# A change to a kernel

A Trainium2 kernel in raw Bass. Each change is traced through the code before it is run; then its result is given, and at the end why.

## The inputs

From the reference program:

~~~python
kernel_name = 'mk_adj_ffn_d1_adj_r2_59a5ae'
_drawn_inputs = setup_inputs
def setup_inputs(seed: int=0):
    np.random.seed(seed)
    _w = jnp.asarray
    def _rec_inputs():
        import jax
        import jax.numpy as jnp
        _gk = jax.random.key(seed)
        x = 7.22e-05 + 1 * jax.random.normal(jax.random.fold_in(_gk, 1), (32, 256, 256), jnp.float32)
        _a = jax.random.bernoulli(jax.random.fold_in(_gk, 2), 0.0625, (256, 256))
        _af = _a.astype(jnp.float32)
        adj = _af
        return (x, adj)
    x, adj = _rec_inputs()
    def _L0_gnn_setup():
        import jax, jax.numpy as jnp
        import numpy as np
        B, N, D = (8, 1024, 256)
        key = jax.random.key(seed)
        k1, k2, k3, k4, k5 = jax.random.split(key, 5)
        neuron_states = jax.random.normal(k1, (B, N, D), dtype=jnp.float32)
        adjacency = jax.random.randint(k2, (N, N), 0, 2).astype(jnp.float32)
        scale = 1.0 / np.sqrt(D)
        Wq = jax.random.normal(k3, (D, D), dtype=jnp.float32) * scale
        Wk = jax.random.normal(k4, (D, D), dtype=jnp.float32) * scale
        Wv = jax.random.normal(k5, (D, D), dtype=jnp.float32) * scale
        return {'neuron_states': neuron_states, 'adjacency': adjacency, 'Wq': Wq, 'Wk': Wk, 'Wv': Wv}
    _L0_gnn_all = _L0_gnn_setup()
    _L0_gnn_in = {k: v for k, v in _L0_gnn_all.items() if k in ('Wq', 'Wk', 'Wv')}
    del _L0_gnn_all
    def _L0_ffn_setup():
        import jax, jax.numpy as jnp
        import numpy as np
        D_MODEL = 256
        NUM_EXPERTS = 8
        TOP_K = 2
        FFN_MULT = 2
        HIDDEN = FFN_MULT * D_MODEL
        BATCH, SEQ = (4, 1024)
        key = jax.random.key(seed)
        k_x, k_g, k_bg, k_w1, k_w3, k_w2 = jax.random.split(key, 6)
        sd = 1.0 / np.sqrt(D_MODEL).astype(np.float32)
        sh = 1.0 / np.sqrt(HIDDEN).astype(np.float32)
        return {'x': jax.random.normal(k_x, (BATCH, SEQ, D_MODEL), dtype=jnp.float32), 'Wg': jax.random.normal(k_g, (D_MODEL, NUM_EXPERTS), dtype=jnp.float32) * sd, 'bg': jax.random.normal(k_bg, (NUM_EXPERTS,), dtype=jnp.float32) * 0.01, 'W1': jax.random.normal(k_w1, (NUM_EXPERTS, D_MODEL, HIDDEN), dtype=jnp.float32) * sd, 'W3': jax.random.normal(k_w3, (NUM_EXPERTS, D_MODEL, HIDDEN), dtype=jnp.float32) * sd, 'W2': jax.random.normal(k_w2, (NUM_EXPERTS, HIDDEN, D_MODEL), dtype=jnp.float32) * sh}
    _L0_ffn_all = _L0_ffn_setup()
    _L0_ffn_in = {k: v for k, v in _L0_ffn_all.items() if k in ('Wg', 'bg', 'W1', 'W3', 'W2')}
    del _L0_ffn_all
    return {'x': x, 'adj': adj, 'L0_gnn_Wq': _L0_gnn_in['Wq'], 'L0_gnn_Wk': _L0_gnn_in['Wk'], 'L0_gnn_Wv': _L0_gnn_in['Wv'], 'L0_ffn_Wg': _L0_ffn_in['Wg'], 'L0_ffn_bg': _L0_ffn_in['bg'], 'L0_ffn_W1': _L0_ffn_in['W1'], 'L0_ffn_W3': _L0_ffn_in['W3'], 'L0_ffn_W2': _L0_ffn_in['W2']}
def setup_inputs(seed=0):
    import zlib
    import numpy as np
    out = dict(_drawn_inputs(seed))
    spreads = {}
    factors = {'L0_ffn_bg': 2.983}
    for name, (base, spread) in spreads.items():
        noise = np.random.default_rng([zlib.crc32(name.encode()), seed]).standard_normal(out[name].shape)
        drawn = base * np.exp(spread * noise) if base else spread * noise
        out[name] = jnp.asarray(drawn.astype(out[name].dtype))
    for name, factor in factors.items():
        out[name] = (out[name] * factor).astype(out[name].dtype)
    return out
~~~

## The kernel

This version passes the check below. Parts that the changes do not touch are left out, as marked.

~~~python
from contextlib import ExitStack
import concourse.bass as bass
from concourse import mybir
ALU = mybir.AluOpType
ACT = mybir.ActivationFunctionType
F32 = mybir.dt.float32
F32R = mybir.dt.float32r
BF16 = mybir.dt.bfloat16
I32 = mybir.dt.int32
U32 = mybir.dt.uint32
AX_X = mybir.AxisListType.X
P = 128
EPS = 1e-5
TOP_K = 2
UNROLL = 4
class Index:
    def __init__(self, base, i=None, unroll=1):
        self.base, self.i, self.unroll = base, i, unroll
    def __add__(self, n):
        return Index(self.base + n, self.i, self.unroll)
    def __sub__(self, n):
        return self + (-n)
    def value(self, scale=1, plus=0):
        if self.i is None:
            return scale * self.base + plus
        return self.i * (scale * self.unroll) + (scale * self.base + plus)
    def before(self, ring=1):
        if self.i is None:
            return self.base // ring
        return self.i * (self.unroll // ring) + self.base // ring
    def place(self, ring):
        return self.base % ring
    def within(self, n):
        return self.i is not None or 0 <= self.base < n
def steps(eng, first, last, rolled_first, rolled_last, unroll, body):
    for k in range(first, rolled_first):
        body(Index(k))
    count = (rolled_last - rolled_first + 1) // unroll
    with eng.Fori(0, count) as i:
        for u in range(unroll):
            body(Index(rolled_first + u, i, unroll))
    for k in range(rolled_first + count * unroll, last + 1):
        body(Index(k))
def wait(eng, sem, count):
    if isinstance(count, int) and count <= 0:
        return
    eng.wait_ge(sem, count)
def hold(eng, held):
    eng.sem_inc(held, 1)
def graph_and_experts(nc, x, adj, w_q, w_k, w_v, w_gate, b_gate, w_1, w_3, w_2, out):
    BATCHES, NODES, D = x.shape
    EXPERTS, _, HID = w_1.shape
    TOKENS = BATCHES * NODES
    NT = NODES // P
    DC = D // P
    HC = HID // P
    TILES = TOKENS // P
    SLOTS = (TOP_K * TOKENS + EXPERTS * (P - 1)) // P
    ROWS = EXPERTS * TILES + (SLOTS - TOP_K * TILES)
    SPARE = ROWS * P
    TABLE = SPARE + P
    assert DC == NT == 2 and HID <= 512 and SLOTS > P and TABLE % P == 0
    S2 = SLOTS - P
    WEIGHTS = DC * HID
    assert WEIGHTS == HC * D
    ctx = ExitStack()
    with ctx:
        def sb(name, shape, dt=F32):
            return ctx.enter_context(nc.sbuf_tensor(name, shape, dt))
        def sem(name):
            return ctx.enter_context(nc.semaphore(name))
        def sems(name, n):
            return [sem(f"{name}{i}") for i in range(n)]
        bank = [ctx.enter_context(nc.psum_tensor(f"bank{i}", [P, 512], F32)) for i in range(8)]
        tables = [nc.dram_tensor(f"table{j}", (TABLE, 2), F32, kind="Internal").ap() for j in range(TOP_K * NT)]
        tokens_dram = nc.dram_tensor("tokens", (TOKENS + P, D), F32, kind="Internal").ap()
        ALIGN = 32
        first_byte = -(-nc.sbuf_base // ALIGN) * ALIGN
        class Area:
            def __init__(self, start, size):
                self.at, self.end = start, start + size
            def __call__(self, name, shape, dt=F32):
                n = mybir.dt.size(dt)
                for m in shape[1:]:
                    n *= m
                t = nc.alloc_sbuf_tensor_at(name, shape, dt, offset=self.at)
                self.at += -(-n // ALIGN) * ALIGN
                assert self.at <= self.end, (name, self.at - self.end)
                return t
        UP = EXPERTS * DC * HID * 4
        DOWN = EXPERTS * HC * D * 4
        LAST = DOWN // EXPERTS
        SLOT = (2 * D + 2 * DC * P + HID + 2 * HC * P + 2 * D) * 4
        up_area = Area(first_byte, 4 * UP)
        down_at = up_area.end
        slot_at = down_at + 2 * DOWN
        keep = Area(slot_at + SLOT, nc.sbuf_usable_end - slot_at - SLOT)
        def weights(name, area, n):
            hi = area(f"{name}_hi", [P, n], F32R)
            at = area.at
            lo = area(f"{name}_lo", [P, n], F32R)
            raw = Area(at, n * 4)(f"{name}_raw", [P, n])
            return hi, lo, raw
# ... lines 104 to 106 left out
        area = Area(slot_at, SLOT)
# ... lines 108 to 111 left out
        ht_hi = area("ht_hi", [P, HC, P], F32R)
        late_at = area.at
        ht_lo = area("ht_lo", [P, HC, P], F32R)
        y = area("y", [P, 2, D])
        area = Area(slot_at, late_at - slot_at)
        by_slot1 = area("by_slot1", [P, TOP_K * NT, P, 2])
        by_slot2 = area("by_slot2", [S2, TOP_K * NT, P, 2])
        area = Area(late_at, slot_at + SLOT - late_at)
        id_sum = area("id_sum", [P, SLOTS])
        is_pad = area("is_pad", [P, SLOTS])
        slot_free = area("slot_free", [1, SLOTS])
        expert_f = area("expert_f", [1, SLOTS])
        area = Area(slot_at, late_at - slot_at)
        zero_rows = area("zero_rows", [P, D])
        blank = area("blank", [P, TABLE // P, 2])
        ER = 4
        ident = keep("ident", [P, P])
        ids = keep("ids", [P, SLOTS], U32)
        gates = keep("gates", [P, SLOTS])
        weights_at = keep("weights_at", [1, SLOTS], I32)
        gather_id = keep("gather_id", [P, 2], U32)
        scatter_id = keep("scatter_id", [P, 2], U32)
        first_free = keep("first_free", [P, EXPERTS])
        start_row = keep("start_row", [P, EXPERTS])
        entry = keep("entry", [P, ER, TOP_K, NT, 2])
        row_u = keep("row_u", [P, ER, TOP_K * NT], U32)
        pad_id = keep("pad_id", [P, 1])
        slot_no = keep("slot_no", [P, 2])
        all_ones = keep("all_ones", [P, EXPERTS])
        count_i = keep("count_i", [P, EXPERTS], I32)
        slots_i = keep("slots_i", [P, EXPERTS], I32)
        slots_of = keep("slots_of", [P, EXPERTS])
        slots_end = keep("slots_end", [P, EXPERTS])
# ... lines 145 to 148 left out
        table_row_u = keep("table_row_u", [P, 2], U32)
        XR = 4
# ... lines 151 to 160 left out
        area = Area(down_at + DOWN, DOWN - LAST)
# ... lines 162 to 184 left out
        area = Area(down_at + DOWN - LAST, LAST)
        xn2 = area("xn2", [P, 2, NT, D])
        area = Area(down_at + 2 * DOWN - LAST, LAST)
# ... lines 188 to 190 left out
        before = area("before", [P, P], BF16)
        ones = area("ones", [P, P], BF16)
        token_no = area("token_no", [P, TILES])
# ... lines 194 to 220 left out
        iotas_made = sem("iotas_made")
        zeros_made = sem("zeros_made")
        consts_made = sem("consts_made")
        blank_made = sem("blank_made")
        blank_stored = sem("blank_stored")
# ... lines 226 to 251 left out
        normsq_ready = sem("normsq_ready")
# ... lines 253 to 263 left out
        xn2t_ready = sem("xn2t_ready")
        logit_done = sem("logit_done")
        logit_ready = sem("logit_ready")
# ... lines 267 to 273 left out
        rank_ready = sem("rank_ready")
# ... lines 275 to 278 left out
        gate_ready = sem("gate_ready")
        id_ready = sem("id_ready")
        entries_stored = sems("entries_stored", TOP_K * NT)
        plan = sem("plan")
        tablerow_ready = sem("tablerow_ready")
        experts_ready = sem("experts_ready")
        byslot1_loaded = sem("byslot1_loaded")
        byslot2_loaded = sem("byslot2_loaded")
        byslot_done = sem("byslot_done")
        ids_ready = sem("ids_ready")
        gates_ready = sem("gates_ready")
        gid_ready = sem("gid_ready")
        sid_ready = sem("sid_ready")
        xg_loaded = sems("xg_loaded", 2)
# ... lines 293 to 310 left out
        xn2t_ps = bank[5][:, :].rearrange("p (c n) -> p c n", c=DC)
        norm_ps = bank[6][:, 0:NT]
        RE = NT * EXPERTS
        logit_ps = bank[7][:, 0:RE].rearrange("p (t e) -> p t e", t=NT)
        rank_ps = bank[6][:, 64:64 + RE].rearrange("p (t e) -> p t e", t=NT)
        count_ps = bank[6][:, 64 + RE:64 + RE + EXPERTS]
        byslot1_ps = bank[7][:, 128:128 + 2 * P].rearrange("p (c s) -> p c s", c=2)
        byslot2_ps = bank[6][:, 128:128 + 2 * S2].rearrange("p (c s) -> p c s", c=2)
        up1_ps, up3_ps = bank[0], bank[1]
        ht_ps = bank[2][:, :].rearrange("p (c n) -> p c n", c=HC)
        xgt_ps = bank[3][:, 0:DC * P].rearrange("p (c n) -> p c n", c=DC)
        down_ps = bank[4][:, 0:D]
        x_rows = x.rearrange("b (t p) d -> (b t) p d", p=P)
        out_rows = out.rearrange("(r p) d -> r p d", p=P)
        token_rows = tokens_dram.rearrange("(r p) d -> r p d", p=P)
        def batch_rows(rows, b):
            return rows[bass.ds(b.value(NT), NT), :, :].rearrange("t p d -> p t d")
        LAG = 6
        G_ROLL = (LAG + 2, LAG + 1 + (BATCHES - LAG - 3) // UNROLL * UNROLL)
# ... lines 330 to 333 left out
        assert not any(G_ROLL[0] <= k <= G_ROLL[1] for k in pieces)
        def up_piece(n, *of):
            e, which = n // 2, n % 2
            return [pair[which][:, e * DC * HID:(e + 1) * DC * HID] for pair in of]
        def down_piece(e, *of):
            return [t[:, e * HC * D:(e + 1) * HC * D] for t in of]
        down_loads = {BATCHES + 2: range(0, 2), BATCHES + 3: range(2, 5), BATCHES + 4: range(5, EXPERTS - 1)}
        down_splits = {BATCHES + 4: range(0, 3), BATCHES + 5: range(3, EXPERTS - 1)}
        def graph_steps(eng, body):
            steps(eng, 0, BATCHES - 1 + LAG, *G_ROLL, UNROLL, body)
        E_ROLL = (3, 3 + (SLOTS - 4) // UNROLL * UNROLL - 1)
        def expert_steps(eng, body):
            steps(eng, 0, SLOTS, *E_ROLL, UNROLL, body)
        block = ctx.enter_context(nc.Block())
        @block.sync
        def _(sp):
            def load_x(b):
                sp.dma_start(x_in[:, b.place(XR)], batch_rows(x_rows, b)).then_inc(x_loaded[b.place(XR)], 16)
            load_x(Index(0))
            for w, to in ((w_q, wq_sb), (w_k, wk_sb), (w_v, wv_sb)):
                sp.dma_start(to[:, :, :], w.rearrange("(c p) d -> p c d", p=P)).then_inc(graph_w_loaded, 16)
            sp.dma_start(adj_sb[:, :, :], adj.rearrange("(t p) n -> p t n", p=P)).then_inc(adj_loaded, 16)
            for b in range(1, XR):
                load_x(Index(b))
            sp.dma_start(wg_sb[:, :, :], w_gate.rearrange("(c p) e -> p c e", p=P)).then_inc(gate_w_loaded, 16)
            sp.dma_start(bg_sb[:, :], b_gate.partition_broadcast(P)).then_inc(gate_w_loaded, 16)
            sp.wait_ge(zeros_made, 1)
            sp.dma_start(token_rows[TILES], zero_rows[:, :]).then_inc(spare_stored, 16)
            sp.dma_start(out_rows[TILES], zero_rows[:, :]).then_inc(spare_stored, 16)
            sp.wait_ge(blank_made, 1)
            for table in tables:
                sp.dma_start(table.rearrange("(p j) c -> p j c", p=P), blank[:, :, :]).then_inc(blank_stored, 16)
            def load_down(e):
                (to,) = down_piece(e, w2_raw)
                sp.dma_start(to.rearrange("p (c n) -> p c n", c=HC),
                             w_2[e].rearrange("(c p) n -> p c n", p=P)).then_inc(down_loaded[e], 16)
            def step(k):
                b = k - 3
                if b.within(BATCHES):
                    wait(sp, x1_ready, b.value(NT, NT))
                    sp.dma_start(batch_rows(out_rows, b), x1[:, b.place(2)]).then_inc(x1_stored[b.place(2)], 16)
                nxt = k + 1
                if nxt.within(BATCHES) and (nxt.i is not None or nxt.base >= XR):
                    load_x(nxt)
                if k.i is None:
                    for e in down_loads.get(k.base, []):
                        if e == 0:
                            sp.wait_ge(rel_done, BATCHES)
                        load_down(e)
                if b.within(BATCHES):
                    wait(sp, xn2_ready, b.value(NT, NT))
                    sp.dma_start(batch_rows(token_rows, b), xn2[:, b.place(2)]).then_inc(xn2_stored[b.place(2)], 16)
            graph_steps(sp, step)
            sp.wait_ge(rowu_ready, BATCHES)
            sp.wait_ge(id_ready, BATCHES * TOP_K)
            sp.wait_ge(gate_ready, BATCHES * TOP_K)
            load_down(EXPERTS - 1)
        @block.gpsimd
        def _(pool):
            pool.memset(ident[:, :], 0.0).then_inc(ident_zero, 1)
            pool.memset(before[:, :], 1.0).then_inc(ident_zero, 1)
            pool.wait_ge(ident_zero, 2)
# ... lines 396 to 413 left out
            pool.iota(pad_id[:, :], [[0, 1]], base=TOKENS + 1, channel_multiplier=1,
                      allow_small_or_imprecise_dtypes=True).then_inc(iotas_made, 1)
            def store_entries(c, kk):
                q = c.place(ER)
                for t in range(NT):
                    j = kk * NT + t
                    wait(pool, entries_stored[j], c.value(16))
                    hold(pool, held_pool)
                    pool.indirect_dma_start(
                        tables[j][:, :], bass.IndirectOffsetOnAxis(row_u[:, q, j:j + 1], 0),
                        entry[:, q, kk, t, :], None).then_inc(entries_stored[j], 16)
            def step(k):
                b = k - 3
                if b.within(BATCHES):
                    wait(pool, normsq_ready, b.value(1, 1))
                    wait(pool, x1_ready, b.value(NT))
                    pool.tensor_tensor(norm_inv[:, :], norm_sq[:, :], half[:, :], ALU.pow).then_inc(norminv_ready, 1)
                if k.within(BATCHES):
                    if k.i is None and k.base == 0:
                        pool.wait_ge(iotas_made, 8)
                    wait(pool, var1_ready, k.value(1, 1))
                    wait(pool, xn_ready, (k - 1).value(NT))
                    pool.tensor_tensor(rstd1[:, k.place(2)], var1[:, k.place(2)], half[:, :],
                                       ALU.pow).then_inc(rstd1_ready, 1)
                c = k - 6
                if c.within(BATCHES):
                    wait(pool, id_ready, c.value(TOP_K, TOP_K))
                    wait(pool, gate_ready, c.value(TOP_K, TOP_K))
                    wait(pool, rowu_ready, c.value(1, 1))
                    if c.i is None and c.base == 0:
                        pool.wait_ge(blank_stored, 16 * len(tables))
                    store_entries(c, 0)
                if b.within(BATCHES):
                    wait(pool, var2_ready, b.value(1, 1))
                    wait(pool, xn2_ready, b.value(NT))
                    pool.tensor_tensor(rstd2[:, :], var2[:, :], half[:, :], ALU.pow).then_inc(rstd2_ready, 1)
                r = k - 5
                if r.within(BATCHES):
                    for stored in entries_stored:
                        wait(pool, stored, (r - ER + 1).value(16))
                    for kk in range(TOP_K):
                        pool.tensor_copy(entry[:, r.place(ER), kk, :, 0], token_no[:, bass.ds(r.value(NT), NT)]) \
                            .then_inc(id_ready, 1)
                if c.within(BATCHES):
                    store_entries(c, 1)
            graph_steps(pool, step)
            pool.wait_ge(tablerow_ready, 1)
            pool.wait_ge(blank_stored, 16 * len(tables))
            for n, to, loaded in ((P, by_slot1, byslot1_loaded), (S2, by_slot2, byslot2_loaded)):
                at = table_row_u[0:n, 0:1] if n == P else table_row_u[0:n, 1:2]
                for j, table in enumerate(tables):
                    pool.wait_ge(entries_stored[j], 16 * BATCHES)
                    pool.indirect_dma_start(to[:, j].rearrange("s p c -> s (p c)"), None,
                                            table.rearrange("(r p) c -> r (p c)", p=P),
                                            bass.IndirectOffsetOnAxis(at, 0)).then_inc(loaded, 16)
            for q in range(2):
                pool.wait_ge(xn2_stored[q], BATCHES // 2 * 16)
                pool.wait_ge(x1_stored[q], BATCHES // 2 * 16)
            pool.wait_ge(spare_stored, 32)
            pool.wait_ge(ids_ready, 1)
            pool.wait_ge(byslot_done, 2)
            def gather(s):
                q = s.place(2)
                wait(pool, xgt_done, (s - 1).value())
                pool.tensor_copy(gather_id[:, q:q + 1], ids[:, bass.ds(s.value(), 1)]).then_inc(gid_ready, 1)
                wait(pool, gid_ready, s.value(1, 1))
                hold(pool, held_pool)
                pool.indirect_dma_start(xg[:, q, :], None, tokens_dram[:, :],
                                        bass.IndirectOffsetOnAxis(gather_id[:, q:q + 1], 0)) \
                    .then_inc(xg_loaded[q], 16)
            def add(s):
                q = s.place(2)
                wait(pool, y_added, (s - 1).value(16))
                pool.tensor_copy(scatter_id[:, q:q + 1], ids[:, bass.ds(s.value(), 1)]).then_inc(sid_ready, 1)
                wait(pool, sid_ready, s.value(1, 1))
                wait(pool, y_added, s.value(16))
                wait(pool, y_ready, s.value(1, 1))
                hold(pool, held_pool)
                pool.indirect_dma_start(out[:, :], bass.IndirectOffsetOnAxis(scatter_id[:, q:q + 1], 0),
                                        y[:, q, :], None, compute_op=ALU.add).then_inc(y_added, 16)
            gather(Index(0))
            gather(Index(1))
            pool.wait_ge(ids_ready, 2)
            def expert_step(s):
                if (s + 2).within(SLOTS):
                    gather(s + 2)
                if (s - 1).within(SLOTS):
                    add(s - 1)
            steps(pool, 0, SLOTS, 3, 3 + (SLOTS - 4) // 2 * 2 - 1, 2, expert_step)
            pool.wait_ge(y_added, 16 * SLOTS)
        @block.scalar
        def _(act):
# ... lines 506 to 510 left out
            act.wait_ge(a_done, 1)
            act.copy(at_hi[:, :, :], g_ps).then_inc(a_hi_ready, 1)
            act.wait_ge(wvt_done, 1)
            act.copy(wvt_hi[:, :, :], v_ps).then_inc(wvt_hi_ready, 1)
            def split_down(e):
                hi, raw = down_piece(e, w2_hi, w2_raw)
                act.wait_ge(down_loaded[e], 16)
                if e == 0:
                    for q in range(2):
                        act.wait_ge(x1_stored[q], BATCHES // 2 * 16)
                if e == EXPERTS - 1:
                    for q in range(2):
                        act.wait_ge(xn2_stored[q], BATCHES // 2 * 16)
                    act.wait_ge(xn2t_done, BATCHES)
                act.copy(hi, raw).then_inc(down_hi_ready, 1)
            def step(k):
                b = k - 1
                if b.within(BATCHES):
                    wait(act, xnt_done, b.value(1, 1))
                    wait(act, rel_done, (b - 1).value())
                    act.copy(xnt_hi[:, b.place(2)], xnt_ps).then_inc(xnthi_ready, 1)
                m = k - 2
                if m.within(BATCHES):
                    wait(act, g_done, m.value(1, 1))
                    wait(act, rel_done, m.value())
                    act.copy(g_hi[:, :, :], g_ps).then_inc(ghi_ready, 1)
                    wait(act, v_done, m.value(1, 1))
                    wait(act, mix_done, m.value())
                    act.copy(v[:, :, :], v_ps).then_inc(v_ready, 1)
                b = k - 4
                if b.within(BATCHES):
                    wait(act, xn2t_done, b.value(1, 1))
                    wait(act, logit_done, b.value())
                    act.copy(xn2_t[:, :, :], xn2t_ps).then_inc(xn2t_ready, 1)
                r = k - 5
                if r.within(BATCHES):
                    wait(act, margin_ready, r.value(1, 1))
                    wait(act, id_ready, r.value(TOP_K, TOP_K))
                    for kk, sign in ((0, 1.0), (1, -1.0)):
                        act.activation(entry[:, r.place(ER), kk, :, 1], margin[:, :], ACT.Sigmoid,
# ... lines 551 to 571 left out
                if k.i is None:
                    for n in pieces.get(k.base, []):
                        hi, raw = up_piece(n, (w1_hi, w3_hi), (w1_raw, w3_raw))
                        act.wait_ge(up_loaded[n], 16)
                        act.copy(hi, raw).then_inc(up_hi_ready, 1)
                    for e in down_splits.get(k.base, []):
                        split_down(e)
            graph_steps(act, step)
            split_down(EXPERTS - 1)
            act.wait_ge(byslot_done, 1)
            act.copy(gates[:, 0:P], byslot1_ps[:, 1, :]).then_inc(gates_ready, 1)
            def transposed(s):
                wait(act, xgt_done, s.value(1, 1))
                act.copy(xgt_hi[:, :, :], xgt_ps).then_inc(xgthi_ready, 1)
            act.wait_ge(byslot_done, 2)
            act.copy(gates[:, P:SLOTS], byslot2_ps[:, 1, :]).then_inc(gates_ready, 1)
            act.wait_ge(gates_ready, 2)
            transposed(Index(0))
            def expert_step(s):
                d = s - 1
                if d.within(SLOTS):
                    wait(act, ht_done, d.value(1, 1))
                    wait(act, down_done, d.value())
                    act.copy(ht_hi[:, :, :], ht_ps).then_inc(hthi_ready, 1)
                if s.within(SLOTS):
                    wait(act, up1_done, s.value(1, 1))
                    wait(act, ht_done, s.value())
                    act.activation(h[:, :], up1_ps[:, :], ACT.Silu).then_inc(silu_ready, 1)
                if (s + 1).within(SLOTS):
                    transposed(s + 1)
                if d.within(SLOTS):
                    wait(act, down_done, d.value(1, 1))
                    wait(act, y_added, (d - 1).value(16))
                    act.activation(y[:, d.place(2), :], down_ps, ACT.Copy,
                                   scale=gates[:, bass.ds(d.value(), 1)]).then_inc(y_ready, 1)
            expert_steps(act, expert_step)
        @block.vector
        def _(dve):
            dve.memset(ones[:, :], 1.0).then_inc(consts_made, 1)
            dve.memset(ones_col[:, :], 1.0).then_inc(consts_made, 1)
            dve.memset(all_ones[:, :], 1.0).then_inc(consts_made, 1)
            dve.memset(blank[:, :, :], 0.0).then_inc(blank_made, 1)
# ... lines 614 to 620 left out
            def split_up(n):
                hi, lo, raw = up_piece(n, (w1_hi, w3_hi), (w1_lo, w3_lo), (w1_raw, w3_raw))
                dve.wait_ge(up_hi_ready, split[n])
                dve.tensor_tensor(lo, raw, hi, ALU.subtract).then_inc(up_lo_ready, 1)
            def lo_of_down(e):
                hi, lo, raw = down_piece(e, w2_hi, w2_lo, w2_raw)
                dve.wait_ge(down_hi_ready, e + 1)
                dve.tensor_tensor(lo, raw, hi, ALU.subtract).then_inc(down_lo_ready, 1)
            def step(k):
                b, m, r, t_ = k - 3, k - 2, k - 5, k - 1
                q, kq, bq = t_.place(2), k.place(2), b.place(2)
                if b.within(BATCHES):
                    wait(dve, norm_done, b.value(1, 1))
                    wait(dve, norminv_ready, b.value())
                    dve.tensor_copy(norm_sq[:, :], norm_ps).then_inc(normsq_ready, 1)
                if r.within(BATCHES):
                    if r.i is None and r.base == 0:
                        dve.wait_ge(gate_w_loaded, 32)
                    wait(dve, logit_done, r.value(1, 1))
                    dve.tensor_tensor(logit[:, :, :], logit_ps,
                                      bg_sb[:, :].unsqueeze(1).to_broadcast([P, NT, EXPERTS]),
                                      ALU.add).then_inc(logit_ready, 1)
                if k.within(BATCHES):
                    wait(dve, x_loaded[k.place(XR)], k.before(XR) * 16 + 16)
                    dve.bn_stats(part1[:, 0, :], x_in[:, k.place(XR), 0, :]).then_inc(part1_ready, 1)
                if r.within(BATCHES):
                    wait(dve, logit_ready, r.value(1, 1))
                    hold(dve, held_dve)
                    for t in range(NT):
                        dve.max(top[:, t, :], logit[:, t, :]).then_inc(top_ready, 1)
                if k.within(BATCHES):
                    for t in range(1, NT):
                        dve.bn_stats(part1[:, t, :], x_in[:, k.place(XR), t, :]).then_inc(part1_ready, 1)
                if r.within(BATCHES):
                    wait(dve, top_ready, r.value(NT, NT))
                    hold(dve, held_dve)
                    for t in range(NT):
                        dve.max_index(top_at[:, t, :], top[:, t, :], logit[:, t, :]).then_inc(topat_ready, 1)
                    wait(dve, gate_ready, r.value(TOP_K))
                    dve.tensor_tensor(margin[:, :], top[:, :, 0], top[:, :, 1], ALU.subtract) \
                        .then_inc(margin_ready, 1)
# ... lines 662 to 680 left out
                def residual(t):
                    if t == 0:
                        wait(dve, norminv_ready, b.value(1, 1))
                        wait(dve, mix_done, b.value(1, 1))
                        wait(dve, x1_stored[bq], b.before(2) * 16)
                        wait(dve, xn2_ready, (b - 1).value(NT))
                    dve.scalar_tensor_tensor(x1[:, bq, t, :], mix_ps[:, t, :], norm_inv[:, t:t + 1],
                                             x_in[:, b.place(XR), t, :], ALU.mult, ALU.add) \
                        .then_inc(x1_ready, 1)
# ... lines 690 to 740 left out
                if b.within(BATCHES):
                    wait(dve, rstd2_ready, b.value(1, 1))
                    wait(dve, xn2_ready, b.value(NT))
                    dve.scalar_tensor_tensor(shift2[:, :], mean2[:, :, 0], -1.0, rstd2[:, :],
                                             ALU.mult, ALU.mult).then_inc(shift2_ready, 1)
                if r.within(BATCHES):
                    wait(dve, picked_ready, r.value(TOP_K, TOP_K))
                    dve.tensor_reduce(row[:, :], picked[:, :, :], AX_X, ALU.add).then_inc(row_ready, 1)
                    wait(dve, row_ready, r.value(1, 1))
                    wait(dve, id_ready, r.value(TOP_K, TOP_K))
                    dve.tensor_scalar(row_u[:, r.place(ER), :], row[:, :], spare_row[:, 0:1], None,
                                      ALU.add).then_inc(rowu_ready, 1)
                if k.i is None:
                    for n in pieces.get(k.base, []):
# ... lines 755 to 759 left out
            dve.wait_ge(free_ready, BATCHES + 1)
            dve.tensor_tensor(count_i[:, :], first_free[:, :], start_row[:, :], ALU.subtract).then_inc(plan, 1)
            dve.wait_ge(plan, n + 1)
            dve.tensor_scalar(count_i[:, :], count_i[:, :], P - 1, None, ALU.add).then_inc(plan, 1)
            dve.wait_ge(plan, n + 2)
            dve.tensor_scalar(slots_i[:, :], count_i[:, :], P.bit_length() - 1, None,
                              ALU.logical_shift_right).then_inc(plan, 1)
            dve.wait_ge(plan, n + 3)
            dve.tensor_copy(slots_of[:, :], slots_i[:, :]).then_inc(plan, 1)
            dve.wait_ge(plan, n + 4)
            dve.tensor_tensor_scan(slots_end[:, :], all_ones[:, :], slots_of[:, :], 0.0, ALU.mult, ALU.add) \
                .then_inc(plan, 1)
            dve.tensor_scalar(slot_gap[:, :], slots_of[:, :], -1.0, float(TILES), ALU.mult, ALU.add).then_inc(plan, 1)
            dve.wait_ge(plan, n + 6)
            for j in range(2):
                dve.tensor_scalar(past[:, j, :], slots_end[:, :], slot_no[:, j:j + 1], None, ALU.is_le) \
                    .then_inc(plan, 1)
            dve.wait_ge(plan, n + 8)
            dve.tensor_tensor(skipped[:, :, :], past[:, :, :],
                              slot_gap[:, :].unsqueeze(1).to_broadcast([P, 2, EXPERTS]), ALU.mult).then_inc(plan, 1)
            dve.wait_ge(plan, n + 9)
            dve.tensor_reduce(table_row[:, :], skipped[:, :, :], AX_X, ALU.add).then_inc(plan, 1)
            dve.wait_ge(plan, n + 10)
            dve.tensor_tensor(table_row_u[:, :], table_row[:, :], slot_no[:, :], ALU.add).then_inc(tablerow_ready, 1)
            dve.tensor_scalar(expert_f[:, :], slot_free[:, :], slots_end[0:1, 0:1], None, ALU.is_ge) \
                .then_inc(plan, 1)
            for e in range(1, EXPERTS):
                dve.wait_ge(plan, n + 10 + e)
                dve.scalar_tensor_tensor(expert_f[:, :], slot_free[:, :], slots_end[0:1, e:e + 1], expert_f[:, :],
                                         ALU.is_ge, ALU.add).then_inc(plan, 1)
            n += 10 + EXPERTS
            dve.wait_ge(plan, n)
            dve.tensor_scalar(weights_at[:, :], expert_f[:, :], float(EXPERTS - 1), float(WEIGHTS), ALU.min, ALU.mult) \
                .then_inc(experts_ready, 1)
            lo_of_down(EXPERTS - 1)
            def name_tokens(c, ps, at):
                dve.wait_ge(byslot_done, c + 1)
                dve.wait_ge(gates_ready, c + 1)
                dve.tensor_copy(id_sum[:, at], ps[:, 0, :]).then_inc(plan, 1)
                dve.wait_ge(plan, n + 2 * c + 1)
                dve.tensor_scalar(is_pad[:, at], id_sum[:, at], 0.0, pad_id[:, 0:1], ALU.is_equal, ALU.mult) \
                    .then_inc(plan, 1)
                dve.wait_ge(plan, n + 2 * c + 2)
                dve.scalar_tensor_tensor(ids[:, at], id_sum[:, at], -1.0, is_pad[:, at], ALU.add, ALU.add) \
                    .then_inc(ids_ready, 1)
            name_tokens(0, byslot1_ps, slice(0, P))
            name_tokens(1, byslot2_ps, slice(P, SLOTS))
            dve.wait_ge(ids_ready, 2)
            def transposed(s):
                wait(dve, xgthi_ready, s.value(1, 1))
                dve.tensor_tensor(xgt_lo[:, :, :], xgt_ps, xgt_hi[:, :, :], ALU.subtract).then_inc(xgtlo_ready, 1)
            transposed(Index(0))
            def expert_step(s):
                d = s - 1
                if d.within(SLOTS):
                    wait(dve, hthi_ready, d.value(1, 1))
                    dve.tensor_tensor(ht_lo[:, :, :], ht_ps, ht_hi[:, :, :], ALU.subtract).then_inc(htlo_ready, 1)
                if s.within(SLOTS):
                    wait(dve, up3_done, s.value(1, 1))
                    wait(dve, silu_ready, s.value(1, 1))
                    dve.tensor_tensor(h[:, :], up3_ps[:, :], h[:, :], ALU.mult).then_inc(h_ready, 1)
                if (s + 1).within(SLOTS):
                    transposed(s + 1)
            expert_steps(dve, expert_step)
        @block.tensor
        def _(pe):
            def product(out_ps, left, right, first, last):
                for i, (a, b) in enumerate(((0, 0), (0, 1), (1, 0))):
                    mm = pe.matmul(out_ps, left[a], right[b], start=(first and i == 0), stop=(last and i == 2))
                return mm
# ... lines 830 to 840 left out
            def step(k):
# ... lines 842 to 885 left out
                if b.within(BATCHES):
                    wait(pe, xn2_ready, b.value(NT, NT))
                    wait(pe, xn2t_ready, b.value())
                    for t in range(NT):
                        for c in range(DC):
# ... lines 891 to 902 left out
                if b.within(BATCHES):
                    if b.i is None and b.base == 0:
                        pe.wait_ge(gate_w_loaded, 32)
                    wait(pe, xn2t_ready, b.value(1, 1))
                    wait(pe, logit_ready, b.value())
                    for t in range(NT):
                        for e in range(DC):
# ... lines 910 to 912 left out
                if m.within(BATCHES):
# ... lines 914 to 921 left out
                    wait(pe, relsq_ready, m.value(1, 1))
                    wait(pe, normsq_ready, m.value())
                    if r.within(BATCHES):
                        wait(pe, free_ready, r.value(1, 2))
                    for t in range(NT):
                        for e in range(NT):
                            mm = pe.matmul(norm_ps[:, t:t + 1], rel_sq[:, e, t * P:(t + 1) * P], ones_col[:, :],
                                           start=(e == 0), stop=(e == NT - 1))
                    mm.then_inc(norm_done, 1)
            graph_steps(pe, step)
            def by_row(n, of, ps):
                for c in range(2):
                    for j in range(len(tables)):
                        mm = pe.matmul(ps[:, c, :], of[:, j, :, c], ident[0:n, 0:n],
                                       start=(j == 0), stop=(j == len(tables) - 1))
                mm.then_inc(byslot_done, 1)
            pe.wait_ge(byslot1_loaded, 16 * len(tables))
            pe.wait_ge(rank_ready, BATCHES)
            pe.wait_ge(free_ready, BATCHES + 1)
            by_row(P, by_slot1, byslot1_ps)
            pe.wait_ge(byslot2_loaded, 16 * len(tables))
            pe.wait_ge(normsq_ready, BATCHES)
            by_row(S2, by_slot2, byslot2_ps)
            pe.wait_ge(experts_ready, 1)
            pe.wait_ge(up_lo_ready, 2 * EXPERTS)
            pe.wait_ge(rel_ready, BATCHES)
            pe.wait_ge(v_ready, BATCHES)
            pe.wait_ge(x1_ready, BATCHES * NT)
            down_at_w, up_at_w, next_at_w = (pe.alloc_register(n) for n in ("down_at_w", "up_at_w", "next_at_w"))
            def read_next(s):
                pe.reg_load(next_at_w, weights_at[0:1, bass.ds(s.value(), 1)])
            def transpose_x(s):
                wait(pe, xg_loaded[s.place(2)], s.before(2) * 16 + 16)
                wait(pe, xgtlo_ready, s.value())
                for c in range(DC):
                    mm = pe.transpose(xgt_ps[:, c, :], xg[:, s.place(2), c * P:(c + 1) * P], ident[:, :])
                mm.then_inc(xgt_done, 1)
# ... lines 959 to 961 left out
            def expert_step(s):
                d = s - 1
                pe.reg_mov(down_at_w, up_at_w)
                pe.reg_mov(up_at_w, next_at_w)
                if d.within(SLOTS):
                    wait(pe, h_ready, d.value(1, 1))
                    wait(pe, htlo_ready, d.value())
                    for c in range(HC):
                        mm = pe.transpose(ht_ps[:, c, :], h[:, c * P:(c + 1) * P], ident[:, :])
                    mm.then_inc(ht_done, 1)
                if s.within(SLOTS):
                    w = pe.snap(up_at_w, min_val=0, max_val=(EXPERTS - 1) * DC * HID)
                    wait(pe, xgtlo_ready, s.value(1, 1))
                    wait(pe, silu_ready, s.value())
                    for c in range(DC):
                        cols = bass.ds(w + c * HID, HID)
                        mm = product(up1_ps[:, :], (xgt_hi[:, c, :], xgt_lo[:, c, :]), (w1_hi[:, cols], w1_lo[:, cols]),
                                     c == 0, c == DC - 1)
                    mm.then_inc(up1_done, 1)
                    wait(pe, h_ready, s.value())
                    for c in range(DC):
                        cols = bass.ds(w + c * HID, HID)
                        mm = product(up3_ps[:, :], (xgt_hi[:, c, :], xgt_lo[:, c, :]), (w3_hi[:, cols], w3_lo[:, cols]),
                                     c == 0, c == DC - 1)
                    mm.then_inc(up3_done, 1)
                if (s + 1).within(SLOTS):
                    transpose_x(s + 1)
                    read_next(s + 1)
                if d.within(SLOTS):
                    w = pe.snap(down_at_w, min_val=0, max_val=(EXPERTS - 1) * HC * D)
                    if d.i is None and d.base == 0:
                        pe.wait_ge(down_lo_ready, EXPERTS)
                    wait(pe, htlo_ready, d.value(1, 1))
                    wait(pe, y_ready, d.value())
                    for c in range(HC):
                        cols = bass.ds(w + c * D, D)
                        mm = product(down_ps, (ht_hi[:, c, :], ht_lo[:, c, :]), (w2_hi[:, cols], w2_lo[:, cols]),
                                     c == 0, c == HC - 1)
                    mm.then_inc(down_done, 1)
            expert_steps(pe, expert_step)
def kernel(x, adj, L0_gnn_Wq, L0_gnn_Wk, L0_gnn_Wv, L0_ffn_Wg, L0_ffn_bg, L0_ffn_W1, L0_ffn_W3, L0_ffn_W2):
# ... lines 1003 to 1009 left out
    for name, a in given.items():
        a = np.ascontiguousarray(a)
        arrays[f"in_{name}"] = a
        args.append(nc.dram_tensor(f"in_{name}", a.shape, mybir.dt.from_np(a.dtype), kind="ExternalInput").ap())
    batches, nodes, d = x.shape
    out = nc.dram_tensor("out", (batches * nodes + P, d), F32, kind="ExternalOutput").ap()
# ... lines 1016 to 1019 left out
~~~

## The check

Each version is built for the chip and then run in the instruction-level simulator with its race detector on. The run must end, and the outputs must be finite and agree with the reference within bounds. A version can fail by a data race, a semaphore race, a deadlock, NaN or inf, wrong values, a read of memory that it has not written, or a refusal by the build. The simulator fills memory that was never written with NaN and refuses most reads of bytes that still belong to an earlier tile.

## Change 1, to the kernel above

~~~diff
--- before.py
+++ after.py
@@ -115,12 +115,11 @@
         y = area("y", [P, 2, D])
         area = Area(slot_at, late_at - slot_at)
         by_slot1 = area("by_slot1", [P, TOP_K * NT, P, 2])
-        by_slot2 = area("by_slot2", [S2, TOP_K * NT, P, 2])
-        area = Area(late_at, slot_at + SLOT - late_at)
-        id_sum = area("id_sum", [P, SLOTS])
-        is_pad = area("is_pad", [P, SLOTS])
+        id_sum1 = area("id_sum1", [P, P])
+        is_pad1 = area("is_pad1", [P, P])
         slot_free = area("slot_free", [1, SLOTS])
         expert_f = area("expert_f", [1, SLOTS])
+        by_slot2 = Area(late_at, slot_at + SLOT - late_at)("by_slot2", [S2, TOP_K * NT, P, 2])
         area = Area(slot_at, late_at - slot_at)
         zero_rows = area("zero_rows", [P, D])
         blank = area("blank", [P, TABLE // P, 2])
@@ -135,6 +134,8 @@
         start_row = keep("start_row", [P, EXPERTS])
         entry = keep("entry", [P, ER, TOP_K, NT, 2])
         row_u = keep("row_u", [P, ER, TOP_K * NT], U32)
+        id_sum2 = keep("id_sum2", [P, S2])
+        is_pad2 = keep("is_pad2", [P, S2])
         pad_id = keep("pad_id", [P, 1])
         slot_no = keep("slot_no", [P, 2])
         all_ones = keep("all_ones", [P, EXPERTS])
@@ -282,8 +283,8 @@
         plan = sem("plan")
         tablerow_ready = sem("tablerow_ready")
         experts_ready = sem("experts_ready")
-        byslot1_loaded = sem("byslot1_loaded")
-        byslot2_loaded = sem("byslot2_loaded")
+        byslot1_loaded = sems("byslot1_loaded", TOP_K * NT)
+        byslot2_loaded = sems("byslot2_loaded", TOP_K * NT)
         byslot_done = sem("byslot_done")
         ids_ready = sem("ids_ready")
         gates_ready = sem("gates_ready")
@@ -314,8 +315,8 @@
         logit_ps = bank[7][:, 0:RE].rearrange("p (t e) -> p t e", t=NT)
         rank_ps = bank[6][:, 64:64 + RE].rearrange("p (t e) -> p t e", t=NT)
         count_ps = bank[6][:, 64 + RE:64 + RE + EXPERTS]
-        byslot1_ps = bank[7][:, 128:128 + 2 * P].rearrange("p (c s) -> p c s", c=2)
-        byslot2_ps = bank[6][:, 128:128 + 2 * S2].rearrange("p (c s) -> p c s", c=2)
+        byslot1_ps = [bank[5 + c][:, 128:128 + P] for c in range(2)]
+        byslot2_ps = [bank[7][:, 128 + c * P:128 + c * P + S2] for c in range(2)]
         up1_ps, up3_ps = bank[0], bank[1]
         ht_ps = bank[2][:, :].rearrange("p (c n) -> p c n", c=HC)
         xgt_ps = bank[3][:, 0:DC * P].rearrange("p (c n) -> p c n", c=DC)
@@ -338,7 +339,7 @@
         def down_piece(e, *of):
             return [t[:, e * HC * D:(e + 1) * HC * D] for t in of]
         down_loads = {BATCHES + 2: range(0, 2), BATCHES + 3: range(2, 5), BATCHES + 4: range(5, EXPERTS - 1)}
-        down_splits = {BATCHES + 4: range(0, 3), BATCHES + 5: range(3, EXPERTS - 1)}
+        down_splits = {BATCHES + 3: range(0, 2)}
         def graph_steps(eng, body):
             steps(eng, 0, BATCHES - 1 + LAG, *G_ROLL, UNROLL, body)
         E_ROLL = (3, 3 + (SLOTS - 4) // UNROLL * UNROLL - 1)
@@ -435,6 +436,13 @@
                     wait(pool, xn_ready, (k - 1).value(NT))
                     pool.tensor_tensor(rstd1[:, k.place(2)], var1[:, k.place(2)], half[:, :],
                                        ALU.pow).then_inc(rstd1_ready, 1)
+                r = k - 5
+                if r.within(BATCHES):
+                    for stored in entries_stored:
+                        wait(pool, stored, (r - ER + 1).value(16))
+                    for kk in range(TOP_K):
+                        pool.tensor_copy(entry[:, r.place(ER), kk, :, 0], token_no[:, bass.ds(r.value(NT), NT)]) \
+                            .then_inc(id_ready, 1)
                 c = k - 6
                 if c.within(BATCHES):
                     wait(pool, id_ready, c.value(TOP_K, TOP_K))
@@ -447,31 +455,23 @@
                     wait(pool, var2_ready, b.value(1, 1))
                     wait(pool, xn2_ready, b.value(NT))
                     pool.tensor_tensor(rstd2[:, :], var2[:, :], half[:, :], ALU.pow).then_inc(rstd2_ready, 1)
-                r = k - 5
-                if r.within(BATCHES):
-                    for stored in entries_stored:
-                        wait(pool, stored, (r - ER + 1).value(16))
-                    for kk in range(TOP_K):
-                        pool.tensor_copy(entry[:, r.place(ER), kk, :, 0], token_no[:, bass.ds(r.value(NT), NT)]) \
-                            .then_inc(id_ready, 1)
                 if c.within(BATCHES):
                     store_entries(c, 1)
             graph_steps(pool, step)
-            pool.wait_ge(tablerow_ready, 1)
-            pool.wait_ge(blank_stored, 16 * len(tables))
-            for n, to, loaded in ((P, by_slot1, byslot1_loaded), (S2, by_slot2, byslot2_loaded)):
-                at = table_row_u[0:n, 0:1] if n == P else table_row_u[0:n, 1:2]
+            def gather_entries(n, at, to, loaded):
                 for j, table in enumerate(tables):
                     pool.wait_ge(entries_stored[j], 16 * BATCHES)
                     pool.indirect_dma_start(to[:, j].rearrange("s p c -> s (p c)"), None,
                                             table.rearrange("(r p) c -> r (p c)", p=P),
-                                            bass.IndirectOffsetOnAxis(at, 0)).then_inc(loaded, 16)
+                                            bass.IndirectOffsetOnAxis(at, 0)).then_inc(loaded[j], 16)
+            pool.wait_ge(tablerow_ready, 1)
+            pool.wait_ge(blank_stored, 16 * len(tables))
+            gather_entries(P, table_row_u[0:P, 0:1], by_slot1, byslot1_loaded)
             for q in range(2):
                 pool.wait_ge(xn2_stored[q], BATCHES // 2 * 16)
                 pool.wait_ge(x1_stored[q], BATCHES // 2 * 16)
             pool.wait_ge(spare_stored, 32)
             pool.wait_ge(ids_ready, 1)
-            pool.wait_ge(byslot_done, 2)
             def gather(s):
                 q = s.place(2)
                 wait(pool, xgt_done, (s - 1).value())
@@ -493,8 +493,10 @@
                                         y[:, q, :], None, compute_op=ALU.add).then_inc(y_added, 16)
             gather(Index(0))
             gather(Index(1))
-            pool.wait_ge(ids_ready, 2)
+            gather_entries(S2, table_row_u[0:S2, 1:2], by_slot2, byslot2_loaded)
             def expert_step(s):
+                if s.i is None and s.base == 1:
+                    pool.wait_ge(ids_ready, 2)
                 if (s + 2).within(SLOTS):
                     gather(s + 2)
                 if (s - 1).within(SLOTS):
@@ -577,15 +579,13 @@
                     for e in down_splits.get(k.base, []):
                         split_down(e)
             graph_steps(act, step)
-            split_down(EXPERTS - 1)
+            for e in range(2, EXPERTS):
+                split_down(e)
             act.wait_ge(byslot_done, 1)
-            act.copy(gates[:, 0:P], byslot1_ps[:, 1, :]).then_inc(gates_ready, 1)
+            act.copy(gates[:, 0:P], byslot1_ps[1]).then_inc(gates_ready, 1)
             def transposed(s):
                 wait(act, xgt_done, s.value(1, 1))
                 act.copy(xgt_hi[:, :, :], xgt_ps).then_inc(xgthi_ready, 1)
-            act.wait_ge(byslot_done, 2)
-            act.copy(gates[:, P:SLOTS], byslot2_ps[:, 1, :]).then_inc(gates_ready, 1)
-            act.wait_ge(gates_ready, 2)
             transposed(Index(0))
             def expert_step(s):
                 d = s - 1
@@ -604,6 +604,10 @@
                     wait(act, y_added, (d - 1).value(16))
                     act.activation(y[:, d.place(2), :], down_ps, ACT.Copy,
                                    scale=gates[:, bass.ds(d.value(), 1)]).then_inc(y_ready, 1)
+                if s.i is None and s.base == 0:
+                    act.wait_ge(byslot_done, 2)
+                    act.copy(gates[:, P:SLOTS], byslot2_ps[1]).then_inc(gates_ready, 1)
+                    act.wait_ge(gates_ready, 2)
             expert_steps(act, expert_step)
         @block.vector
         def _(dve):
@@ -791,20 +795,19 @@
             dve.wait_ge(plan, n)
             dve.tensor_scalar(weights_at[:, :], expert_f[:, :], float(EXPERTS - 1), float(WEIGHTS), ALU.min, ALU.mult) \
                 .then_inc(experts_ready, 1)
-            lo_of_down(EXPERTS - 1)
-            def name_tokens(c, ps, at):
+            for e in range(2, EXPERTS):
+                lo_of_down(e)
+            def name_tokens(c, ps, id_sum, is_pad, at):
                 dve.wait_ge(byslot_done, c + 1)
-                dve.wait_ge(gates_ready, c + 1)
-                dve.tensor_copy(id_sum[:, at], ps[:, 0, :]).then_inc(plan, 1)
+                dve.tensor_copy(id_sum[:, :], ps[0]).then_inc(plan, 1)
                 dve.wait_ge(plan, n + 2 * c + 1)
-                dve.tensor_scalar(is_pad[:, at], id_sum[:, at], 0.0, pad_id[:, 0:1], ALU.is_equal, ALU.mult) \
+                dve.tensor_scalar(is_pad[:, :], id_sum[:, :], 0.0, pad_id[:, 0:1], ALU.is_equal, ALU.mult) \
                     .then_inc(plan, 1)
                 dve.wait_ge(plan, n + 2 * c + 2)
-                dve.scalar_tensor_tensor(ids[:, at], id_sum[:, at], -1.0, is_pad[:, at], ALU.add, ALU.add) \
+                dve.scalar_tensor_tensor(ids[:, at], id_sum[:, :], -1.0, is_pad[:, :], ALU.add, ALU.add) \
                     .then_inc(ids_ready, 1)
-            name_tokens(0, byslot1_ps, slice(0, P))
-            name_tokens(1, byslot2_ps, slice(P, SLOTS))
-            dve.wait_ge(ids_ready, 2)
+            name_tokens(0, byslot1_ps, id_sum1, is_pad1, slice(0, P))
+            dve.wait_ge(ids_ready, 1)
             def transposed(s):
                 wait(dve, xgthi_ready, s.value(1, 1))
                 dve.tensor_tensor(xgt_lo[:, :, :], xgt_ps, xgt_hi[:, :, :], ALU.subtract).then_inc(xgtlo_ready, 1)
@@ -820,6 +823,9 @@
                     dve.tensor_tensor(h[:, :], up3_ps[:, :], h[:, :], ALU.mult).then_inc(h_ready, 1)
                 if (s + 1).within(SLOTS):
                     transposed(s + 1)
+                if s.i is None and s.base == 0:
+                    dve.wait_ge(gates_ready, 2)
+                    name_tokens(1, byslot2_ps, id_sum2, is_pad2, slice(P, SLOTS))
             expert_steps(dve, expert_step)
         @block.tensor
         def _(pe):
@@ -929,19 +935,17 @@
                                            start=(e == 0), stop=(e == NT - 1))
                     mm.then_inc(norm_done, 1)
             graph_steps(pe, step)
-            def by_row(n, of, ps):
-                for c in range(2):
-                    for j in range(len(tables)):
-                        mm = pe.matmul(ps[:, c, :], of[:, j, :, c], ident[0:n, 0:n],
+            def by_row(n, of, loaded, ps):
+                for j in range(len(tables)):
+                    pe.wait_ge(loaded[j], 16)
+                    for c in range(2):
+                        mm = pe.matmul(ps[c], of[:, j, :, c], ident[0:n, 0:n],
                                        start=(j == 0), stop=(j == len(tables) - 1))
                 mm.then_inc(byslot_done, 1)
-            pe.wait_ge(byslot1_loaded, 16 * len(tables))
-            pe.wait_ge(rank_ready, BATCHES)
+            pe.wait_ge(xn2t_ready, BATCHES)
+            pe.wait_ge(normsq_ready, BATCHES)
             pe.wait_ge(free_ready, BATCHES + 1)
-            by_row(P, by_slot1, byslot1_ps)
-            pe.wait_ge(byslot2_loaded, 16 * len(tables))
-            pe.wait_ge(normsq_ready, BATCHES)
-            by_row(S2, by_slot2, byslot2_ps)
+            by_row(P, by_slot1, byslot1_loaded, byslot1_ps)
             pe.wait_ge(experts_ready, 1)
             pe.wait_ge(up_lo_ready, 2 * EXPERTS)
             pe.wait_ge(rel_ready, BATCHES)
@@ -987,6 +991,9 @@
                 if (s + 1).within(SLOTS):
                     transpose_x(s + 1)
                     read_next(s + 1)
+                if s.i is None and s.base == 0:
+                    pe.wait_ge(logit_ready, BATCHES)
+                    by_row(S2, by_slot2, byslot2_loaded, byslot2_ps)
                 if d.within(SLOTS):
                     w = pe.snap(down_at_w, min_val=0, max_val=(EXPERTS - 1) * HC * D)
                     if d.i is None and d.base == 0:
~~~

### Trace

1. The diff by hunk.
 - SBUF areas: `by_slot1`, then `id_sum1`, `is_pad1`, `slot_free`, `expert_f` lie in `slot_at..late_at`; `by_slot2` moves to `late_at`.
 - `id_sum2`, `is_pad2` go to `keep`.
 - `byslot1_loaded` and `byslot2_loaded` become four semaphores each.
 - `byslot1_ps` uses banks 5 and 6; `byslot2_ps` is two ranges of bank 7.
 - `down_splits` shrinks to experts 0 and 1 at step 35; the rest run after the graph loop, on ScalarE and VectorE.
 - Pool: the id copy for `r` moves before the stores of `c`; the second table gather runs after `gather(Index(1))`.
 - ScalarE, VectorE and PE do the second part inside expert step 0; `by_row` has j outermost and c inside.

2. Sizes. TOKENS = 8192, TILES = 64, SLOTS = 17400 // 128 = 135, S2 = 7, ROWS = 512 + 7 = 519, TABLE = 520 * 128. SLOT = 3072 floats = 12288 bytes. `by_slot1` and the old `by_slot2` were 4096 bytes each and filled an area of at least 8192. Behind `late_at`, `ht_lo` and `y` take 2048 each, so 4096 bytes are there if lines 108 to 111 fill the rest of SLOT, and `by_slot2` fits. `keep` gains 64 bytes and loses nothing; its total cannot be formed.

3. New offsets from `slot_at`: `by_slot1` 0..4096, `id_sum1` 4096..4608, `is_pad1` 4608..5120, `slot_free` 5120..5664 (540 rounded to 544), `expert_f` 5664..6208. Below 8192, so no assert.

4. Which other names own those bytes? `area = Area(slot_at, late_at - slot_at)` is made anew for `zero_rows`, 1024 bytes at 0, and `blank`, `[P, 520, 2]` = 4160 bytes, at 1024..5184. So `blank` and `slot_free` share bytes 5120..5184 on partition 0: `blank[0, 512:520, :]` is `slot_free[0, 0:16]`. Before the change `slot_free` lay behind `late_at`, clear of `blank`.

5. Are those two ordered? `blank` is written by `dve.memset(blank[:, :, :], 0.0)` near the head of VectorE's stream and read by SP's four table stores after `blank_made`. The writer of `slot_free` is in no printed line (gpsimd prologue partly left out). It is read late by `dve.tensor_scalar(expert_f...)`, and it holds slot numbers along the free axis. The printed Pool code after `pad_id` never writes it, nor does printed VectorE code; `pool.wait_ge(iotas_made, 8)` at step 0 shows eight increments of `iotas_made` made at the start, `pad_id` the last printed. The first printed Pool wait on `blank_stored` is at c = 0, step 6. An early write of `slot_free` thus has no printed order against the memset or the DMA reads. The outcome is a write against a write or read on 64 bytes. If the memset lands last, slots 0..15 read 0. Only a late write in an unprinted line would avoid it.

6. The other overlaps in that area: `id_sum1` and `is_pad1` are written after `byslot_done` 1, whose gathers waited for `blank_stored`, so `blank` is dead. `h` is written by Silu after `up1_done`, which follows `experts_ready` and `xgtlo_ready`; the readers of `expert_f` and `is_pad1` precede those on VectorE. Closed by those waits. `xg` over `by_slot1`: Pool waits `ids_ready` 1, after `byslot_done` 1.

7. `by_slot2` over `ht_lo` and `y`: PE runs `by_row(S2, ...)` in step 0, before the step-1 transposes that give `ht_done`, hence before `ht_lo` and `y` are written.

8. PSUM, first part. `byslot1_ps` c = 0 is in bank 5, c = 1 in bank 6. `xn2t_ready` 32 and `normsq_ready` 32 and `free_ready` 33 retire the earlier readers. Two banks, so each group's start clears only its own bits. ScalarE reads bank 6 and VectorE bank 5, so dropping the `gates_ready` wait makes no collision there.

9. PSUM, second part. `byslot2_ps = [bank[7][:, 128 + c * P:...] for c in range(2)]` puts both groups in bank 7. Trips: j = 0, c = 0 starts and writes columns 128..134; j = 0, c = 1 starts and writes 256..262; j = 1, c = 0 has `start=False`. The Trainium skill, page "PSUM — Partial Sum Buffer", states that a `first_mm` matmul clears the written bits of the whole 2 KiB bank over its quadrants. So at j = 1, c = 0 the bits are clear and the matmul overwrites table 0's ids. For c = 1 nothing clears afterwards, and all four tables sum. The old loop had c outermost, so each group was complete before the next start.

10. Does that matter numerically? Slots 128 to 134 lose every id from table 0: the sum is 0, `is_pad` turns it into the spare row, and a token's expert output is missing. With 16384 assignments over eight experts, some rounding slots past 128 hold tokens unless all counts divide evenly by 128. Finite wrong values follow on a chip.

11. Pool order. `r = k - 5` now waits `entries_stored` for `r - 3`, stored at step k - 2; earlier Pool work, so no cycle. `gather_entries` for S2 waits only on finished counts. `ids_ready` 2 is waited at s = 1; PE step 0 runs `by_row` after `transpose_x(1)`, which needs `xgtlo_ready` 1, given before the loop. ScalarE and VectorE reach their second parts after `transposed(1)`. No deadlock.

12. Semaphores per table, each reaching 16 once, waited at 16: better than a shared count. `split_down(0)` at step 35 needs `x1_stored` of batch 31, issued by SP at step 34. VectorE's loop over splits is in lines 755 to 759, left out.

13. Weighing. Two faults stand: the unordered share of `blank` and `slot_free` at the very start, and the clobbered sum in bank 7 at expert step 0. The second rests wholly on printed lines, but comes late; the first is met at the head of the run by the race detector, with the writer's place inferred from printed counts. The forecast is a data race, with wrong values behind it.

Verdict before the run: it fails with a data race (chance of passing: 3 in 100).

### Result

The version failed with a data race.

~~~text
RaceCondition: Single-core race (core 0)
WRITE(slot_free_68) without proper synchronization with prior op WRITE(blank_72) which is DVE instruction #4, but this WRITE is only synchronized with DVE instructions through #0.
Prior Instruction I-1929 : DVE Memset out=[dt.float32@blank_72_set:[[1040, 128], [1, 1040]]] mode=Const constant=0  update:S[blank_made]++1
Current Instruction I-330 :  PL Iota out=[dt.float32@slot_free_68_set:[[135, 1], [1, 135]]] pattern=[[1, 135]] base=0 channel_multiplier=0  update:S[iotas_made]++1
~~~

## Trying a fix

Step 5 holds: the Pool Iota on `slot_free` and DVE Memset #4 on `blank` share bytes 5120..5184, and Pool's order reaches only DVE #0. Step 9 holds too: the `byslot2_ps` groups clear each other in bank 7. Both get separate places.

~~~diff
--- before.py
+++ after.py
@@ -118,6 +118,6 @@
         id_sum1 = area("id_sum1", [P, P])
         is_pad1 = area("is_pad1", [P, P])
+        expert_f = area("expert_f", [1, SLOTS])
         slot_free = area("slot_free", [1, SLOTS])
-        expert_f = area("expert_f", [1, SLOTS])
         by_slot2 = Area(late_at, slot_at + SLOT - late_at)("by_slot2", [S2, TOP_K * NT, P, 2])
         area = Area(slot_at, late_at - slot_at)
@@ -317,5 +317,5 @@
         count_ps = bank[6][:, 64 + RE:64 + RE + EXPERTS]
         byslot1_ps = [bank[5 + c][:, 128:128 + P] for c in range(2)]
-        byslot2_ps = [bank[7][:, 128 + c * P:128 + c * P + S2] for c in range(2)]
+        byslot2_ps = [bank[7 - 2 * c][:, 128 + c * P:128 + c * P + S2] for c in range(2)]
         up1_ps, up3_ps = bank[0], bank[1]
         ht_ps = bank[2][:, :].rearrange("p (c n) -> p c n", c=HC)
~~~

`slot_free` moves to 5664..6208, past `blank`'s end at 5184. `expert_f` takes 5120..5664, written after `id_ready` counts that follow Pool's `blank_stored` wait. The second gate sum moves to bank 5, whose earlier VectorE read precedes `xgtlo_ready` 1; each start now clears one sum only. No space or count changes. Unprinted tiles under the earlier `down_splits`, or another hidden race, remain the main risk. Chance of passing: 77 in 100.

The patched version passed the check.

The run bears out the new order in `slot_at..late_at`. The patch takes `slot_free` out of the bytes of `blank` and gives up no part of the change. The bank 5 hunk was not run alone, nor was the patched version run on a chip, so the bank fault is not proven by a run. "clear each other" is false: only the start of c = 1 clears the other group. Nor did the bank fault need separate places on a chip: with both groups left in bank 7, no start on c = 1 of the second part would also do there, since the start of c = 0 has cleared the bits of the whole bank. The first part would keep both starts, as its groups lie in two banks.

## Why change 1 failed

Engines have independent streams joined only by semaphores, as the Trainium skill's architecture page states; none joins the writer of `slot_free` to the memset of `blank`. In the passing kernel `slot_free` lay behind `late_at`.

For the bank, the skill's PSUM page gives the rule of step 9. The old c-outer loop protected the sums.

A chip could compute wrong values (not run): an iota landing between the memset and the table stores puts slot numbers into rows 512 to 519 of the tables, and the four tables are summed into the ids.

The trace in hindsight. Steps 4 and 5 decided it. The iota's place was inferred from `iotas_made, 8`, since its line was left out; the message confirms it.

Step 11 is false at "for `r - 3`, stored at step k - 2". `(r - ER + 1).value(16)` asks for r - 3 stores per semaphore, the last being batch r - 4 = k - 9, stored at step k - 3. It is still earlier Pool work.

Step 2's fit and step 6's placing of `h` and `xg` lean on left-out lines 108 to 111.

Step 6 also misses an overlap. If those lines fill the rest of SLOT, `ht_hi` starts at 6144, and `expert_f` at 5664..6208 reaches into it; in the patched version `slot_free` does. It is ordered: `ht_hi` is written after `ht_done` 1, which follows PE's wait on `experts_ready`, and the readers of both tiles have finished by then.

Step 10 is too sure in "Finite wrong values follow". On a chip that needs table 0 to have filled a row in slots 128 to 134, which the trace does not show.

The failing run stopped before the second fault, and the patched version lacks it, so no run showed it.

To carry over. When a buffer moves into a byte range that another chain of names also covers, add up both chains in bytes. For each two accesses to shared bytes of which at least one is a write, find what orders them; between engines that is a chain of semaphore waits. Constants made early, such as iotas, count as writes too.
